# A change to a kernel

A Trainium2 kernel in raw Bass. Each change is traced through the code before it is run; then its result is given, and at the end why.

## The inputs

From the reference program:

~~~python
kernel_name = 'mk_dlrm_tower_d1_rec_r8_282c28'
~~~

The reference program's inputs, by name, type and shape:

~~~text
r_dense_features: float32 [2048, 128]
ids: int32 [2048, 26]
tbl_0: float32 [1250, 128]
tbl_1: float32 [1250, 128]
tbl_2: float32 [125000, 128]
tbl_3: float32 [1000, 128]
tbl_4: float32 [1000, 128]
tbl_5: float32 [1000, 128]
tbl_6: float32 [12500, 128]
tbl_7: float32 [1250, 128]
tbl_8: float32 [1000, 128]
tbl_9: float32 [1250, 128]
tbl_10: float32 [1000, 128]
tbl_11: float32 [1000, 128]
tbl_12: float32 [1250, 128]
tbl_13: float32 [12500, 128]
tbl_14: float32 [1250, 128]
tbl_15: float32 [12500, 128]
tbl_16: float32 [1000, 128]
tbl_17: float32 [1250, 128]
tbl_18: float32 [1000, 128]
tbl_19: float32 [1250, 128]
tbl_20: float32 [12500, 128]
tbl_21: float32 [1000, 128]
tbl_22: float32 [1000, 128]
tbl_23: float32 [12500, 128]
tbl_24: float32 [1250, 128]
tbl_25: float32 [12500, 128]
W_top1: float32 [607, 512]
b_top1: float32 [512]
W_top2: float32 [512, 256]
b_top2: float32 [256]
W_top3: float32 [256, 1]
~~~

## The kernel

This version passes the check below.

~~~python
from contextlib import ExitStack
import numpy as np
import concourse.bass as bass
from concourse import mybir
F32 = mybir.dt.float32
F16 = mybir.dt.float16
BF16 = mybir.dt.bfloat16
I16 = mybir.dt.int16
I32 = mybir.dt.int32
ALU = mybir.AluOpType
ACT = mybir.ActivationFunctionType
B, D, NF = 2048, 128, 27
NE = NF - 1
P = 128
TILES = B // P
SLOTS = 32
NJ = NF - 1
Q, G = 4, P // 4
N1, N2 = 512, 256
VOCAB = [1250, 1250, 125000, 1000, 1000, 1000, 12500, 1250, 1000, 1250, 1000, 1000, 1250, 12500, 1250,
         12500, 1000, 1250, 1000, 1250, 12500, 1000, 1000, 12500, 1250, 12500]
VS = 1000
VC = 8
VPAD = VC * P
NHOT = 8
PER_GROUP = 4
LOOKED = [f for f, v in enumerate(VOCAB) if v == VS][:NHOT]
FETCHED = [f for f in range(NE) if f not in LOOKED]
NFETCH = len(FETCHED)
SLOT_FEATURE = [0] + [f + 1 for f in FETCHED] + [f + 1 for f in LOOKED]
NFIRST = 8
def groups_of(t):
    slots = list(range(1, 1 + NFETCH))
    groups = [slots[a:a + PER_GROUP] for a in range(0, NFETCH, PER_GROUP)]
    if t < 2:
        extra = list(range(1 + NFETCH + NFIRST, NF))
        groups += [extra[a:a + PER_GROUP] for a in range(0, len(extra), PER_GROUP)]
    return groups
GROUPS = [(t, slots) for t in range(TILES) for slots in groups_of(t)]
FIRST = [[t for t, _ in GROUPS].index(t) for t in range(TILES)] + [len(GROUPS)]
PLACES = 13
ROWS_AT = [16 * sum(len(s) for _, s in GROUPS[i % PLACES:i + 1:PLACES]) for i in range(len(GROUPS))]
PER_PAIR = [NFIRST] + [NHOT] * (TILES // 2 - 1)
LOOK_AT = [sum(PER_PAIR[:k]) for k in range(TILES // 2 + 1)]
RING = 4
XT = 4
WIDE = 2 * P
HALVES = 2
ROW = P * NF + SLOTS - NF
BG = G // HALVES
UNITS = 4
UG = G // UNITS
RECTS = []
_at = 0
for _s in range(0, NJ, 3):
    _c = min(3, NJ - _s)
    RECTS.append((_s, _c, min(_s + 3, NJ), _at))
    _at += _c * RECTS[-1][2]
PAIRS = _at
KP = -(-PAIRS // P)
K1, K2 = KP + 1, N1 // P
M1, M2 = N1 // P, N2 // P
LOADS = 5
EARLY = 8
WIDE_PART = 512
DENSE_PARTS = [(j, m) for j in range(EARLY * P // WIDE_PART) for m in range(M1)]
BATCHES = [(t, t + 1) for t in range(0, TILES - 2, 2)] + [(TILES - 2,), (TILES - 1,)]
PARTS = [(0, 1), (2, 3)]
def pair_rows():
    rows = np.full(KP * P, -1, np.int64)
    for s, c, r, off in RECTS:
        for a in range(c):
            for i in range(r):
                j = s + a + 1
                if i < j:
                    x, y = sorted((SLOT_FEATURE[i], SLOT_FEATURE[j]))
                    rows[off + a * r + i] = D + x * NF - x * (x + 1) // 2 + y - x - 1
    return rows
def build(nc, dense_t, ids, ids_hot, tables, hot_tables, w1p, w1a, w1b, b1, w2, b2, w3, out):
    with ExitStack() as ctx:
        def sb(name, shape, dt=F32):
            return ctx.enter_context(nc.sbuf_tensor(name, shape, dt))
        def sem(name):
            return ctx.enter_context(nc.semaphore(name))
        ident = sb("ident", [P, P])
        ids_sb = sb("ids_sb", [P, TILES, NE], I32)
        ids_16 = sb("ids_16", [P, 2, NHOT, WIDE], I16)
        row_of = sb("row_of", [P, VC])
        emb = sb("emb", [P, PLACES, PER_GROUP, D])
        parts = sb("parts", [P, NHOT, 3, VC, D], BF16)
        onehot = sb("onehot", [P, RING, VC, WIDE], BF16)
        xt = sb("xt", [P, XT, ROW])
        stage = emb[:, PLACES - 4:PLACES, :, :].rearrange("p (k c) f d -> p k (c f) d", k=2)
        late = sb("late", [P, NJ * SLOTS + KP * WIDE + M2 * WIDE])
        rest = late[:, 0:2 * VC * D].rearrange("p (k c d) -> p k c d", k=2, c=VC)
        turned = late[:, 0:NJ * SLOTS].rearrange("p (j g) -> p j g", j=NJ)
        pairs_t = late[:, NJ * SLOTS:NJ * SLOTS + KP * WIDE].rearrange("p (c s) -> p c s", c=KP)
        h2 = late[:, NJ * SLOTS + KP * WIDE:].rearrange("p (m s) -> p m s", m=M2)
        dense_sb = sb("dense_sb", [P, B])
        pairs = sb("pairs", [P, 2, KP * P])
        h1 = sb("h1", [P, M1, WIDE])
        y_sb = sb("y_sb", [1, 2, WIDE])
        w1_sb = sb("w1_sb", [P, K1, N1])
        w1b_sb = h1[:, 0:N1 // WIDE, :].rearrange("p m s -> p (m s)")
        dense_1 = sb("dense_1", [P, M1, EARLY * P])
        w2_sb = sb("w2_sb", [P, K2, N2])
        w3_sb = sb("w3_sb", [P, M2])
        b1_sb = sb("b1_sb", [P, M1])
        b2_sb = sb("b2_sb", [P, M2])
        p_fetch = ctx.enter_context(nc.psum_tensor("p_fetch", [P, 2, PER_GROUP, P], F32))
        p_hot = ctx.enter_context(nc.psum_tensor("p_hot", [P, 2, 512], F32))
        pgram = ctx.enter_context(nc.psum_tensor("pgram", [P, HALVES, 512], F32))
        pmix = ctx.enter_context(nc.psum_tensor("pmix", [P, 512], F32))
        ph1 = ctx.enter_context(nc.psum_tensor("ph1", [P, 512], F32))
        ppairs = pmix[:, 0:KP * P].rearrange("p (k s) -> p k s", k=KP)
        s_zero = sem("s_zero")
        s_ident = sem("s_ident")
        s_row_of = sem("s_row_of")
        s_pads = sem("s_pads")
        s_ids = [sem("s_ids_first"), sem("s_ids_rest")]
        s_ids_hot = [sem(f"s_ids_hot{k}") for k in range(2)]
        s_dense = sem("s_dense")
        s_weights = sem("s_weights")
        s_w1ab = sem("s_w1ab")
        s_w1 = sem("s_w1")
        s_part_1 = sem("s_part_1")
        s_dense_1 = sem("s_dense_1")
        s_added = sem("s_added")
        s_stage = [sem(f"s_stage{k}") for k in range(2)]
        s_part = [sem(f"s_part{k}") for k in range(3)]
        s_rest = sem("s_rest")
        s_hot = sem("s_hot")
        s_looked = sem("s_looked")
        s_rows = [sem(f"s_rows{k}") for k in range(PLACES)]
        s_turned = sem("s_turned")
        s_x_fetch = sem("s_x_fetch")
        s_x_hot = sem("s_x_hot")
        s_x_dense = sem("s_x_dense")
        s_gram = sem("s_gram")
        s_flip = sem("s_flip")
        s_pick = [sem("s_pick_dve"), sem("s_pick_act")]
        s_pp = sem("s_pp")
        s_pe = sem("s_pe")
        s_l1 = sem("s_l1")
        s_r1 = sem("s_r1")
        s_l2 = sem("s_l2")
        s_r2 = sem("s_r2")
        s_l3 = sem("s_l3")
        s_y = sem("s_y")
        s_out = [sem("s_out0"), sem("s_out1")]
        block = ctx.enter_context(nc.Block())
        def wait(eng, s, value):
            if value > 0:
                eng.wait_ge(s, value)
        def features(t, first, n):
            rows = xt[:, t % XT, 0:P * NF].rearrange("p (g q f) -> p q g f", q=Q, f=NF)
            return rows[:, :, :, first:first + n]
        def pairs_bank(t):
            return ppairs if t < TILES - 1 else p_fetch[:, len(GROUPS) % 2, 0:KP, :]
        last_ph1 = [p_hot[:, 1, 0:P], p_fetch[:, (len(GROUPS) - 1) % 2, 0, :], p_hot[:, 0, 0:P], ph1[:, 0:P]]
        last_ph2 = [pgram[:, m, 0:P] for m in range(M2)]
        def layer1_bank(b, part):
            return p_hot[:, 0, :] if part == 1 and b == len(BATCHES) - 2 else ph1
        def width(b):
            return P * len(BATCHES[b])
        @block.sync
        def _(sp):
            def load_ids_hot(k):
                if k >= 2:
                    sp.wait_ge(s_hot, LOOK_AT[k - 1])
                sp.dma_start(ids_16[:, k % 2, :, :].rearrange("p n s -> p (n s)"),
                             ids_hot[k:k + 1, :].partition_broadcast(P)).then_inc(s_ids_hot[k % 2], 16)
            def load_table(n):
                if n >= 2:
                    sp.wait_ge(s_rest, n - 1)
                sp.dma_start(stage[:, n % 2, :, :],
                             hot_tables[n].rearrange("(p c) d -> p c d", c=VC)).then_inc(s_stage[n % 2], 16)
            def store(b):
                sp.wait_ge(s_y, b + 1)
                first = P * BATCHES[b][0]
                sp.dma_start(out[first:first + width(b), :].rearrange("s o -> o s"),
                             y_sb[:, b % 2, 0:width(b)]).then_inc(s_out[b % 2], 16)
            sp.dma_start(ids_sb[:, 0, :], ids[:, 0, :]).then_inc(s_ids[0], 16)
            load_table(0)
            load_ids_hot(0)
            load_table(1)
            sp.dma_start(w1_sb[:, KP, :], w1a).then_inc(s_w1ab, 16)
            sp.dma_start(w1b_sb, w1b).then_inc(s_w1ab, 16)
            sp.dma_start(dense_sb[:], dense_t).then_inc(s_dense, 16)
            sp.dma_start(ids_sb[:, 1:TILES, :], ids[:, 1:TILES, :]).then_inc(s_ids[1], 16)
            load_table(2)
            load_table(3)
            load_ids_hot(1)
            for n in range(4, NHOT):
                load_table(n)
            loads = [(w1_sb[:, 0:KP, :], w1p.rearrange("(c p) n -> p c n", p=P)),
                     (w2_sb[:], w2.rearrange("(c p) n -> p c n", p=P)),
                     (w3_sb[:], w3), (b1_sb[:], b1), (b2_sb[:], b2)]
            assert len(loads) == LOADS
            for dst, src in loads:
                sp.dma_start(dst, src).then_inc(s_weights, 16)
            for k in range(2, TILES // 2):
                load_ids_hot(k)
                if k >= 4:
                    store(k - 4)
            for b in range(TILES // 2 - 4, len(BATCHES)):
                store(b)
            for k in range(2):
                sp.wait_ge(s_out[k], 16 * len(BATCHES[k::2]))
        @block.gpsimd
        def _(pool):
            pool.memset(ident[:], 0.0).then_inc(s_zero, 1)
            pool.iota(row_of[:], pattern=[[1, VC]], base=0, channel_multiplier=VC,
                      allow_small_or_imprecise_dtypes=True).then_inc(s_row_of, 1)
            pool.wait_ge(s_zero, 1)
            pool.affine_select(out=ident[:], in_=ident[:], compare_op=ALU.not_equal, fill=1.0, base=0,
                               pattern=[[-1, P]], channel_multiplier=1).then_inc(s_ident, 1)
            def gather(i):
                t, slots = GROUPS[i]
                if i >= PLACES:
                    pool.wait_ge(s_turned, i - PLACES + 1)
                if i == PLACES - 4:
                    pool.wait_ge(s_rest, NHOT)
                for n, slot in enumerate(slots):
                    f = SLOT_FEATURE[slot] - 1
                    pool.indirect_dma_start(
                        out=emb[:, i % PLACES, n, :], out_offset=None, in_=tables[f],
                        in_offset=bass.IndirectOffsetOnAxis(ap=ids_sb[:, t, f:f + 1], axis=0),
                    ).then_inc(s_rows[i % PLACES], 16)
            pool.wait_ge(s_ids[0], 16)
            for i in range(FIRST[1]):
                gather(i)
            pool.wait_ge(s_ids[1], 16)
            for i in range(FIRST[1], len(GROUPS)):
                gather(i)
        @block.tensor
        def _(pe):
            def turn(t, g):
                i = FIRST[t] + g
                pe.wait_ge(s_rows[i % PLACES], ROWS_AT[i])
                wait(pe, s_x_fetch, i - 1)
                for n in range(len(GROUPS[i][1])):
                    last = pe.transpose(p_fetch[:, i % 2, n, :], emb[:, i % PLACES, n, :], ident[:])
                last.then_inc(s_turned, 1)
            def look(k, table, halves=(0, 1)):
                at = LOOK_AT[k] + table
                if 0 in halves:
                    wait(pe, s_x_hot, at - 1)
                    pe.wait_ge(s_hot, at + 1)
                    if k < 2:
                        pe.wait_ge(s_part[2], table + 1)
                products = [(part, v) for part in range(3) for v in range(VC)]
                for half in halves:
                    for part, v in products[12 * half:12 * half + 12]:
                        last = pe.matmul(p_hot[:, at % 2, 0:WIDE], parts[:, table, part, v, :], onehot[:, at % RING, v, :],
                                         start=((part, v) == products[0]), stop=((part, v) == products[-1]))
                if 1 in halves:
                    last.then_inc(s_looked, 1)
            def gram(t, u):
                half = u * HALVES // UNITS
                if u == 0:
                    pe.wait_ge(s_x_fetch, FIRST[t + 1])
                    pe.wait_ge(s_x_hot, LOOK_AT[t // 2 + 1])
                    pe.wait_ge(s_x_dense, t + 1)
                wait(pe, s_flip, HALVES * (t - 1) + half + 1)
                for c in range(u * UG - half * BG, (u + 1) * UG - half * BG):
                    for q in range(Q):
                        first = ((half * BG + c) * Q + q) * NF
                        last = pe.matmul(pgram[SLOTS * q:SLOTS * q + SLOTS, half, c * NJ:c * NJ + NJ],
                                         xt[:, t % XT, first:first + SLOTS], xt[:, t % XT, first + 1:first + NF],
                                         start=True, stop=True)
                last.then_inc(s_gram, 1)
            def turn_pairs(t, b):
                for s in s_pick:
                    pe.wait_ge(s, t + 1)
                wait(pe, s_pe, t)
                if t == 0:
                    pe.wait_ge(s_dense_1, len(DENSE_PARTS))
                if t < TILES - 1:
                    wait(pe, s_y, b)
                else:
                    pe.wait_ge(s_x_fetch, len(GROUPS))
                for c in range(KP):
                    last = pe.transpose(pairs_bank(t)[:, c, :], pairs[:, t % 2, bass.ts(c, P)], ident[:])
                last.then_inc(s_pp, 1)
            def dense_part(i):
                j, m = DENSE_PARTS[i]
                if i == 0:
                    pe.wait_ge(s_dense, 16)
                    pe.wait_ge(s_w1, 1)
                wait(pe, s_dense_1, i - 1)
                pe.matmul((ph1, pmix)[i % 2][:, :], w1_sb[:, KP, bass.ts(m, P)],
                          dense_sb[:, WIDE_PART * j:WIDE_PART * (j + 1)], start=True, stop=True).then_inc(s_part_1, 1)
            def layer1(b, part):
                n = width(b)
                chunks = K1 if BATCHES[b][0] >= EARLY else KP
                pe.wait_ge(s_pe, BATCHES[b][-1] + 1)
                if b < len(BATCHES) - 2 or part == 0:
                    wait(pe, s_r1, 2 * b + part)
                else:
                    pe.wait_ge(s_x_hot, LOOK_AT[-1])
                if (b, part) == (0, 0):
                    pe.wait_ge(s_weights, 16 * LOADS)
                    pe.wait_ge(s_dense_1, len(DENSE_PARTS))
                for at, m in enumerate(PARTS[part]):
                    for c in range(chunks):
                        rhs = pairs_t[:, c, 0:n] if c < KP else dense_sb[:, P * BATCHES[b][0]:P * BATCHES[b][0] + n]
                        last = pe.matmul(layer1_bank(b, part)[:, at * n:at * n + n], w1_sb[:, c, bass.ts(m, P)], rhs,
                                         start=(c == 0), stop=(c == chunks - 1))
                last.then_inc(s_l1, 1)
            def layer2(b):
                n = width(b)
                wait(pe, s_y, b)
                for m in range(M2):
                    for c in range(K2):
                        if m == 0 and c % 2 == 0:
                            pe.wait_ge(s_r1, 2 * b + c // 2 + 1)
                        last = pe.matmul(pmix[:, m * n:m * n + n], w2_sb[:, c, bass.ts(m, P)], h1[:, c, 0:n],
                                         start=(c == 0), stop=(c == K2 - 1))
                last.then_inc(s_l2, 1)
            def layer3(b):
                n = width(b)
                pe.wait_ge(s_r2, b + 1)
                for c in range(M2):
                    last = pe.matmul(pmix[0:1, 0:n], w3_sb[:, c:c + 1], h2[:, c, 0:n], start=(c == 0),
                                     stop=(c == M2 - 1))
                last.then_inc(s_l3, 1)
            def last_layer1_dense():
                pe.wait_ge(s_x_fetch, len(GROUPS))
                pe.wait_ge(s_x_hot, LOOK_AT[-1])
                pe.wait_ge(s_r1, 2 * len(BATCHES) - 2)
                for m in range(M1):
                    pe.matmul(last_ph1[m], w1_sb[:, KP, bass.ts(m, P)], dense_sb[:, B - P:B], start=True, stop=False)
            def last_layers():
                b = len(BATCHES) - 1
                pe.wait_ge(s_pe, TILES)
                for m in range(M1):
                    for c in range(KP):
                        last = pe.matmul(last_ph1[m], w1_sb[:, c, bass.ts(m, P)], pairs_t[:, c, 0:P], start=False,
                                         stop=(c == KP - 1))
                    last.then_inc(s_l1, 1)
                for s in s_pick:
                    pe.wait_ge(s, TILES)
                for m in range(M2):
                    for c in range(K2):
                        if m == 0:
                            pe.wait_ge(s_r1, 2 * b + c + 1)
                        last = pe.matmul(last_ph2[m], w2_sb[:, c, bass.ts(m, P)], h1[:, c, 0:P], start=(c == 0),
                                         stop=(c == K2 - 1))
                    last.then_inc(s_l2, 1)
                pe.wait_ge(s_y, b)
                for c in range(M2):
                    pe.wait_ge(s_r2, b + c + 1)
                    last = pe.matmul(pmix[0:1, 0:P], w3_sb[:, c:c + 1], h2[:, c, 0:P], start=(c == 0), stop=(c == M2 - 1))
                last.then_inc(s_l3, 1)
            pe.wait_ge(s_ident, 1)
            for g in range(FIRST[1]):
                if g < NFIRST:
                    look(0, g)
                turn(0, g)
                dense_part(g)
            for table in range(FIRST[1], NFIRST):
                look(0, table)
                dense_part(table)
            pe.wait_ge(s_pads, 3)
            for t in range(1, TILES - 1):
                k = (t + 1) // 2
                if t % 2 == 1:
                    look(k, 0)
                    turn(t, 0)
                    gram(t - 1, 0)
                    look(k, 1, (0,))
                    gram(t - 1, 1)
                    look(k, 1, (1,))
                    turn(t, 1)
                    gram(t - 1, 2)
                    if t >= 3:
                        layer1((t - 3) // 2, 0)
                    turn(t, 2)
                    gram(t - 1, 3)
                    look(k, 2)
                    turn(t, 3)
                    if t >= 3:
                        layer1((t - 3) // 2, 1)
                    look(k, 3)
                    for g in range(4, FIRST[t + 1] - FIRST[t]):
                        turn(t, g)
                else:
                    look(k, 4)
                    turn(t, 0)
                    gram(t - 1, 0)
                    look(k, 5, (0,))
                    gram(t - 1, 1)
                    look(k, 5, (1,))
                    turn(t, 1)
                    gram(t - 1, 2)
                    if t >= 4:
                        layer2(t // 2 - 2)
                    gram(t - 1, 3)
                    turn(t, 2)
                    if t >= 4:
                        layer3(t // 2 - 2)
                    look(k, 6)
                    turn(t, 3)
                    turn_pairs(t - 2, t // 2 - 1)
                    look(k, 7)
                    turn_pairs(t - 1, t // 2 - 1)
                    turn(t, 4)
            t = TILES - 1
            pair, one, two = len(BATCHES) - 3, len(BATCHES) - 2, len(BATCHES) - 1
            turn(t, 0)
            gram(t - 1, 0)
            gram(t - 1, 1)
            layer1(pair, 0)
            turn(t, 1)
            gram(t - 1, 2)
            gram(t - 1, 3)
            layer1(pair, 1)
            turn(t, 2)
            layer2(pair)
            turn(t, 3)
            layer3(pair)
            turn_pairs(t - 1, one)
            layer1(one, 0)
            layer1(one, 1)
            layer2(one)
            turn(t, 4)
            for u in range(UNITS):
                gram(t, u)
            last_layer1_dense()
            layer3(one)
            turn_pairs(t, two)
            last_layers()
        def pick(eng, copy, t, rects, engine):
            eng.wait_ge(s_flip, HALVES * (t + 1))
            wait(eng, s_pp, t - 1)
            for s, c, r, off in rects:
                last = copy(pairs[:, t % 2, off:off + c * r].rearrange("p (c r) -> p c r", c=c),
                            turned[:, s:s + c, 0:r])
            last.then_inc(s_pick[engine], 1)
        @block.vector
        def _(dve):
            def copy(dst, src):
                return dve.tensor_copy(dst, src)
            def first_rest(n):
                dve.wait_ge(s_part[0], n + 1)
                if n >= 2:
                    dve.wait_ge(s_part[2], n - 1)
                dve.tensor_tensor(rest[:, n % 2, :, :], stage[:, n % 2, :, :],
                                  parts[:, n, 0, :, :], ALU.subtract).then_inc(s_rest, 1)
            def last_part(n):
                dve.wait_ge(s_part[1], n + 1)
                dve.tensor_tensor(parts[:, n, 2, :, :], rest[:, n % 2, :, :],
                                  parts[:, n, 1, :, :], ALU.subtract).then_inc(s_part[2], 1)
            def make_hot(k, table):
                at = LOOK_AT[k] + table
                if table == 0:
                    dve.wait_ge(s_ids_hot[k % 2], 16 * (k // 2 + 1))
                wait(dve, s_looked, at - RING + 1)
                for v in range(VC):
                    last = dve.tensor_scalar(onehot[:, at % RING, v, :], ids_16[:, k % 2, table, :], row_of[:, v:v + 1],
                                             None, ALU.is_equal)
                last.then_inc(s_hot, 1)
            def make_hot_until(at, end):
                for n in range(at, min(end, LOOK_AT[-1])):
                    k = [n < a for a in LOOK_AT].index(True) - 1
                    make_hot(k, n - LOOK_AT[k])
                return max(at, min(end, LOOK_AT[-1]))
            def flip(t):
                dve.wait_ge(s_gram, UNITS * (t + 1))
                for s in s_pick:
                    wait(dve, s, t)
                dve.transpose(turned.rearrange("p j (b c) -> p j b c", b=HALVES),
                              pgram[:, :, 0:BG * NJ].rearrange("p b (c j) -> p j b c", c=BG)).then_inc(s_flip, HALVES)
            def add_dense(b, part):
                dve.wait_ge(s_l1, 2 * b + part + 1)
                both = ph1[:, 0:2 * WIDE].rearrange("p (m s) -> p m s", m=2)
                dve.tensor_tensor(both, both, dense_1[:, PARTS[part][0]:PARTS[part][1] + 1, WIDE * b:WIDE * (b + 1)],
                                  ALU.add).then_inc(s_added, 1)
            def relu2(b):
                n = width(b)
                dve.wait_ge(s_l2, b + 1)
                wait(dve, s_l3, b)
                for m in range(M2):
                    last = dve.tensor_scalar(h2[:, m, 0:n], pmix[:, m * n:m * n + n], b2_sb[:, m:m + 1], 0.0,
                                             ALU.add, ALU.max)
                last.then_inc(s_r2, 1)
            def put_y(b):
                dve.wait_ge(s_l3, b + 1)
                wait(dve, s_out[b % 2], 16 * (b // 2))
                copy(y_sb[:, b % 2, 0:width(b)], pmix[0:1, 0:width(b)]).then_inc(s_y, 1)
            dve.memset(xt[:, :, P * NF:ROW], 0.0).then_inc(s_pads, 1)
            for k in range(2):
                dve.memset(pairs[:, k, PAIRS:KP * P], 0.0).then_inc(s_pads, 1)
            dve.wait_ge(s_row_of, 1)
            first_rest(0)
            last_part(0)
            make_hot(0, 0)
            first_rest(1)
            dve.wait_ge(s_w1ab, 32)
            dve.tensor_tensor(w1_sb[:, KP, :], w1_sb[:, KP, :], w1b_sb, ALU.add).then_inc(s_w1, 1)
            for n in range(1, NHOT):
                if n + 1 < NHOT:
                    first_rest(n + 1)
                last_part(n)
                make_hot_until(n, n + 1)
            made = make_hot_until(NHOT, NFIRST + RING)
            dve.wait_ge(s_part[2], NHOT)
            for t in range(1, TILES):
                made = make_hot_until(made, made + 1)
                made = make_hot_until(made, made + 1)
                if t % 2 == 0 and t >= 4:
                    relu2(t // 2 - 2)
                flip(t - 1)
                pick(dve, copy, t - 1, RECTS[0::2], 0)
                if t % 2 == 0 and t >= 4:
                    put_y(t // 2 - 2)
                early = t % 2 == 1 and 3 <= t < EARLY + 3
                if early:
                    add_dense((t - 3) // 2, 0)
                made = make_hot_until(made, made + 1)
                if early:
                    add_dense((t - 3) // 2, 1)
                made = make_hot_until(made, made + 1)
            t = TILES - 1
            pair, one, two = len(BATCHES) - 3, len(BATCHES) - 2, len(BATCHES) - 1
            relu2(pair)
            put_y(pair)
            relu2(one)
            flip(t)
            pick(dve, copy, t, RECTS[0::2], 0)
            put_y(one)
            dve.wait_ge(s_l3, two)
            for m in range(M2):
                dve.wait_ge(s_l2, two + m + 1)
                dve.tensor_scalar(h2[:, m, 0:P], last_ph2[m], b2_sb[:, m:m + 1], 0.0, ALU.add, ALU.max).then_inc(s_r2, 1)
            put_y(two)
        @block.scalar
        def _(act):
            def copy(dst, src):
                return act.activation(dst, src, ACT.Copy)
            def round_table(n):
                act.wait_ge(s_stage[n % 2], 16 * (n // 2 + 1))
                copy(parts[:, n, 0, :, :], stage[:, n % 2, :, :]).then_inc(s_part[0], 1)
            def round_rest(n):
                act.wait_ge(s_rest, n + 1)
                copy(parts[:, n, 1, :, :], rest[:, n % 2, :, :]).then_inc(s_part[1], 1)
            def free_x(t):
                wait(act, s_gram, UNITS * (t - XT + 1))
            def copy_dense(t):
                if t == 0:
                    act.wait_ge(s_dense, 16)
                free_x(t)
                copy(features(t, 0, 1)[:, :, :, 0], dense_sb[:, bass.ts(t, P)].rearrange("p (q g) -> p q g", q=Q)
                     ).then_inc(s_x_dense, 1)
            def copy_fetch(t, g):
                i = FIRST[t] + g
                act.wait_ge(s_turned, i + 1)
                if g == 0:
                    free_x(t)
                slots = GROUPS[i][1]
                copy(features(t, slots[0], len(slots)),
                     p_fetch[:, i % 2, 0:len(slots), :].rearrange("p f (q g) -> p q g f", q=Q)).then_inc(s_x_fetch, 1)
            def copy_hot(k, table):
                at = LOOK_AT[k] + table
                act.wait_ge(s_looked, at + 1)
                if table == 0:
                    free_x(2 * k + 1)
                t = 2 * k % XT
                rows = xt[:, t:t + 2, 0:P * NF].rearrange("p t (g q f) -> p t q g f", q=Q, f=NF)
                copy(rows[:, :, :, :, 1 + NFETCH + table],
                     p_hot[:, at % 2, 0:WIDE].rearrange("p (t q g) -> p t q g", t=2, q=Q)).then_inc(s_x_hot, 1)
            def copy_pairs(t):
                act.wait_ge(s_pp, t + 1)
                b = [t in tiles for tiles in BATCHES].index(True)
                wait(act, s_l1, 2 * b)
                at = P * (t - BATCHES[b][0])
                copy(pairs_t[:, :, at:at + P], pairs_bank(t)).then_inc(s_pe, 1)
            def copy_dense_part(i):
                j, m = DENSE_PARTS[i]
                act.wait_ge(s_part_1, i + 1)
                copy(dense_1[:, m, WIDE_PART * j:WIDE_PART * (j + 1)], (ph1, pmix)[i % 2][:, :]).then_inc(s_dense_1, 1)
            def relu1(b, part):
                n = width(b)
                if BATCHES[b][0] < EARLY:
                    act.wait_ge(s_added, 2 * b + part + 1)
                else:
                    act.wait_ge(s_l1, 2 * b + part + 1)
                wait(act, s_l2, b)
                for at, m in enumerate(PARTS[part]):
                    last = act.activation(h1[:, m, 0:n], layer1_bank(b, part)[:, at * n:at * n + n], ACT.Relu,
                                          bias=b1_sb[:, m:m + 1])
                last.then_inc(s_r1, 1)
            round_table(0)
            round_rest(0)
            round_table(1)
            for n in range(1, NHOT):
                if n + 1 < NHOT:
                    round_table(n + 1)
                round_rest(n)
                if n == 2:
                    copy_dense(0)
                if n >= 2:
                    if n - 2 < NFIRST:
                        copy_hot(0, n - 2)
                    if n - 2 < FIRST[1]:
                        copy_fetch(0, n - 2)
                    copy_dense_part(n - 2)
            for table in range(NHOT - 2, NFIRST):
                copy_hot(0, table)
                copy_dense_part(table)
            copy_dense(1)
            for t in range(1, TILES - 1):
                k = (t + 1) // 2
                if t % 2 == 1:
                    copy_hot(k, 0)
                    copy_fetch(t, 0)
                    copy_hot(k, 1)
                    copy_fetch(t, 1)
                    copy_dense(t + 1)
                    pick(act, copy, t - 1, RECTS[1::2], 1)
                    copy_fetch(t, 2)
                    if t >= 3:
                        relu1((t - 3) // 2, 0)
                    copy_hot(k, 2)
                    copy_fetch(t, 3)
                    if t >= 3:
                        relu1((t - 3) // 2, 1)
                    copy_hot(k, 3)
                    for g in range(4, FIRST[t + 1] - FIRST[t]):
                        copy_fetch(t, g)
                else:
                    copy_hot(k, 4)
                    copy_fetch(t, 0)
                    copy_hot(k, 5)
                    copy_fetch(t, 1)
                    copy_dense(t + 1)
                    copy_fetch(t, 2)
                    pick(act, copy, t - 1, RECTS[1::2], 1)
                    copy_hot(k, 6)
                    copy_fetch(t, 3)
                    copy_pairs(t - 2)
                    copy_hot(k, 7)
                    copy_pairs(t - 1)
                    copy_fetch(t, 4)
            t = TILES - 1
            pair, one, two = len(BATCHES) - 3, len(BATCHES) - 2, len(BATCHES) - 1
            copy_fetch(t, 0)
            pick(act, copy, t - 1, RECTS[1::2], 1)
            relu1(pair, 0)
            copy_fetch(t, 1)
            relu1(pair, 1)
            copy_fetch(t, 2)
            copy_fetch(t, 3)
            copy_pairs(t - 1)
            relu1(one, 0)
            relu1(one, 1)
            copy_fetch(t, 4)
            pick(act, copy, t, RECTS[1::2], 1)
            copy_pairs(t)
            act.wait_ge(s_l2, two)
            for m in range(M1):
                act.wait_ge(s_l1, 2 * two + m + 1)
                act.activation(h1[:, m, 0:P], last_ph1[m], ACT.Relu, bias=b1_sb[:, m:m + 1]).then_inc(s_r1, 1)
def kernel(**inputs):
    import concourse.bacc as bacc
    from concourse.bass_utils import run_bass_kernel_spmd
    w1 = np.asarray(inputs["W_top1"])
    rows = pair_rows()
    w1p = np.zeros((KP * P, N1), w1.dtype)
    w1p[rows >= 0] = w1[rows[rows >= 0]]
    ids = np.asarray(inputs["ids"])
    arrays = {
        "dense_t": np.asarray(inputs["r_dense_features"]).T,
        "ids": ids.reshape(TILES, P, NE).transpose(1, 0, 2),
        "ids_hot": ids[:, LOOKED].astype(np.int16).reshape(TILES // 2, WIDE, NHOT).transpose(0, 2, 1)
                   .reshape(TILES // 2, NHOT * WIDE),
        **{f"tbl_{f}": inputs[f"tbl_{f}"] for f in FETCHED},
        **{f"tbl_{f}": np.pad(np.asarray(inputs[f"tbl_{f}"]), ((0, VPAD - VS), (0, 0))) for f in LOOKED},
        "w1p": w1p, "w1a": w1[0:D], "w1b": w1[w1.shape[0] - D:],
        "b1": np.asarray(inputs["b_top1"]).reshape(M1, P).T,
        "w2": inputs["W_top2"], "b2": np.asarray(inputs["b_top2"]).reshape(M2, P).T,
        "w3": np.asarray(inputs["W_top3"]).reshape(M2, P).T,
    }
    arrays = {n: np.ascontiguousarray(a) for n, a in arrays.items()}
    nc = bacc.Bacc("TRN2", target_bir_lowering=False, num_devices=1)
    aps = {n: nc.dram_tensor(n, a.shape, mybir.dt.from_np(a.dtype), kind="ExternalInput").ap()
           for n, a in arrays.items()}
    out = nc.dram_tensor("out", (B, 1), F32, kind="ExternalOutput").ap()
    build(nc, aps["dense_t"], aps["ids"], aps["ids_hot"], {f: aps[f"tbl_{f}"] for f in range(NE)},
          [aps[f"tbl_{f}"] for f in LOOKED], aps["w1p"], aps["w1a"], aps["w1b"], aps["b1"], aps["w2"], aps["b2"],
          aps["w3"], out)
    return run_bass_kernel_spmd(nc, [arrays], core_ids=[0]).results[0]["out"]
~~~

## The check

Each version is built for the chip and then run in the instruction-level simulator with its race detector on. The run must end, and the outputs must be finite and agree with the reference within bounds. A version can fail by a data race, a semaphore race, a deadlock, NaN or inf, wrong values, a read of memory that it has not written, or a refusal by the build. The simulator fills memory that was never written with NaN and refuses most reads of bytes that still belong to an earlier tile.

## Change 1, to the kernel above

~~~diff
--- before.py
+++ after.py
@@ -43,6 +43,7 @@
 PER_PAIR = [NFIRST] + [NHOT] * (TILES // 2 - 1)
 LOOK_AT = [sum(PER_PAIR[:k]) for k in range(TILES // 2 + 1)]
 RING = 4
+VH = VC // 2
 XT = 4
 WIDE = 2 * P
 HALVES = 2
@@ -119,7 +120,7 @@
         s_pads = sem("s_pads")
         s_ids = [sem("s_ids_first"), sem("s_ids_rest")]
         s_ids_hot = [sem(f"s_ids_hot{k}") for k in range(2)]
-        s_dense = sem("s_dense")
+        s_dense = [sem("s_dense_first"), sem("s_dense_rest")]
         s_weights = sem("s_weights")
         s_w1ab = sem("s_w1ab")
         s_w1 = sem("s_w1")
@@ -167,7 +168,7 @@
         def _(sp):
             def load_ids_hot(k):
                 if k >= 2:
-                    sp.wait_ge(s_hot, LOOK_AT[k - 1])
+                    sp.wait_ge(s_hot, 2 * LOOK_AT[k - 1])
                 sp.dma_start(ids_16[:, k % 2, :, :].rearrange("p n s -> p (n s)"),
                              ids_hot[k:k + 1, :].partition_broadcast(P)).then_inc(s_ids_hot[k % 2], 16)
             def load_table(n):
@@ -175,6 +176,8 @@
                     sp.wait_ge(s_rest, n - 1)
                 sp.dma_start(stage[:, n % 2, :, :],
                              hot_tables[n].rearrange("(p c) d -> p c d", c=VC)).then_inc(s_stage[n % 2], 16)
+            def load_dense(half):
+                sp.dma_start(dense_sb[:, bass.ts(half, B // 2)], dense_t[:, bass.ts(half, B // 2)]).then_inc(s_dense[half], 16)
             def store(b):
                 sp.wait_ge(s_y, b + 1)
                 first = P * BATCHES[b][0]
@@ -186,12 +189,15 @@
             load_table(1)
             sp.dma_start(w1_sb[:, KP, :], w1a).then_inc(s_w1ab, 16)
             sp.dma_start(w1b_sb, w1b).then_inc(s_w1ab, 16)
-            sp.dma_start(dense_sb[:], dense_t).then_inc(s_dense, 16)
+            load_table(2)
             sp.dma_start(ids_sb[:, 1:TILES, :], ids[:, 1:TILES, :]).then_inc(s_ids[1], 16)
-            load_table(2)
             load_table(3)
+            load_dense(0)
+            load_table(4)
             load_ids_hot(1)
-            for n in range(4, NHOT):
+            load_table(5)
+            load_dense(1)
+            for n in range(6, NHOT):
                 load_table(n)
             loads = [(w1_sb[:, 0:KP, :], w1p.rearrange("(c p) n -> p c n", p=P)),
                      (w2_sb[:], w2.rearrange("(c p) n -> p c n", p=P)),
@@ -244,18 +250,20 @@
                 last.then_inc(s_turned, 1)
             def look(k, table, halves=(0, 1)):
                 at = LOOK_AT[k] + table
-                if 0 in halves:
-                    wait(pe, s_x_hot, at - 1)
-                    pe.wait_ge(s_hot, at + 1)
-                    if k < 2:
-                        pe.wait_ge(s_part[2], table + 1)
-                products = [(part, v) for part in range(3) for v in range(VC)]
                 for half in halves:
-                    for part, v in products[12 * half:12 * half + 12]:
-                        last = pe.matmul(p_hot[:, at % 2, 0:WIDE], parts[:, table, part, v, :], onehot[:, at % RING, v, :],
-                                         start=((part, v) == products[0]), stop=((part, v) == products[-1]))
-                if 1 in halves:
-                    last.then_inc(s_looked, 1)
+                    if half == 0:
+                        wait(pe, s_x_hot, at - 1)
+                    if k == 0 or half == 0:
+                        pe.wait_ge(s_hot, 2 * at + 1 + half if k == 0 else 2 * at + 2)
+                    for part in range(3):
+                        if k == 0 and half == 0 or k == 1 and half == 0 and part == 2:
+                            pe.wait_ge(s_part[part], table + 1)
+                        for v in range(half * VH, half * VH + VH):
+                            last = pe.matmul(p_hot[:, at % 2, 0:WIDE], parts[:, table, part, v, :], onehot[:, at % RING, v, :],
+                                             start=(half == 0 and part == 0 and v == 0),
+                                             stop=(half == 1 and part == 2 and v == VC - 1))
+                    if half == 1:
+                        last.then_inc(s_looked, 1)
             def gram(t, u):
                 half = u * HALVES // UNITS
                 if u == 0:
@@ -286,7 +294,7 @@
             def dense_part(i):
                 j, m = DENSE_PARTS[i]
                 if i == 0:
-                    pe.wait_ge(s_dense, 16)
+                    pe.wait_ge(s_dense[0], 16)
                     pe.wait_ge(s_w1, 1)
                 wait(pe, s_dense_1, i - 1)
                 pe.matmul((ph1, pmix)[i % 2][:, :], w1_sb[:, KP, bass.ts(m, P)],
@@ -339,6 +347,7 @@
                         last = pe.matmul(last_ph1[m], w1_sb[:, c, bass.ts(m, P)], pairs_t[:, c, 0:P], start=False,
                                          stop=(c == KP - 1))
                     last.then_inc(s_l1, 1)
+                layer3(b - 1)
                 for s in s_pick:
                     pe.wait_ge(s, TILES)
                 for m in range(M2):
@@ -358,10 +367,13 @@
                 if g < NFIRST:
                     look(0, g)
                 turn(0, g)
-                dense_part(g)
+                if g >= 2:
+                    dense_part(g - 2)
             for table in range(FIRST[1], NFIRST):
                 look(0, table)
-                dense_part(table)
+                dense_part(table - 2)
+            for i in range(NFIRST - 2, len(DENSE_PARTS)):
+                dense_part(i)
             pe.wait_ge(s_pads, 3)
             for t in range(1, TILES - 1):
                 k = (t + 1) // 2
@@ -420,16 +432,15 @@
             layer2(pair)
             turn(t, 3)
             layer3(pair)
+            turn(t, 4)
             turn_pairs(t - 1, one)
+            for u in range(UNITS):
+                gram(t, u)
             layer1(one, 0)
             layer1(one, 1)
+            turn_pairs(t, two)
             layer2(one)
-            turn(t, 4)
-            for u in range(UNITS):
-                gram(t, u)
             last_layer1_dense()
-            layer3(one)
-            turn_pairs(t, two)
             last_layers()
         def pick(eng, copy, t, rects, engine):
             eng.wait_ge(s_flip, HALVES * (t + 1))
@@ -452,15 +463,17 @@
                 dve.wait_ge(s_part[1], n + 1)
                 dve.tensor_tensor(parts[:, n, 2, :, :], rest[:, n % 2, :, :],
                                   parts[:, n, 1, :, :], ALU.subtract).then_inc(s_part[2], 1)
-            def make_hot(k, table):
+            def make_hot(k, table, halves=(0, 1)):
                 at = LOOK_AT[k] + table
-                if table == 0:
-                    dve.wait_ge(s_ids_hot[k % 2], 16 * (k // 2 + 1))
-                wait(dve, s_looked, at - RING + 1)
-                for v in range(VC):
-                    last = dve.tensor_scalar(onehot[:, at % RING, v, :], ids_16[:, k % 2, table, :], row_of[:, v:v + 1],
-                                             None, ALU.is_equal)
-                last.then_inc(s_hot, 1)
+                if 0 in halves:
+                    if table == 0:
+                        dve.wait_ge(s_ids_hot[k % 2], 16 * (k // 2 + 1))
+                    wait(dve, s_looked, at - RING + 1)
+                for half in halves:
+                    for v in range(half * VH, half * VH + VH):
+                        last = dve.tensor_scalar(onehot[:, at % RING, v, :], ids_16[:, k % 2, table, :], row_of[:, v:v + 1],
+                                                 None, ALU.is_equal)
+                    last.then_inc(s_hot, 1)
             def make_hot_until(at, end):
                 for n in range(at, min(end, LOOK_AT[-1])):
                     k = [n < a for a in LOOK_AT].index(True) - 1
@@ -493,17 +506,20 @@
             for k in range(2):
                 dve.memset(pairs[:, k, PAIRS:KP * P], 0.0).then_inc(s_pads, 1)
             dve.wait_ge(s_row_of, 1)
-            first_rest(0)
-            last_part(0)
-            make_hot(0, 0)
-            first_rest(1)
+            for n in range(2):
+                first_rest(n)
+                make_hot(0, n, (0,))
+                last_part(n)
+                make_hot(0, n, (1,))
             dve.wait_ge(s_w1ab, 32)
             dve.tensor_tensor(w1_sb[:, KP, :], w1_sb[:, KP, :], w1b_sb, ALU.add).then_inc(s_w1, 1)
-            for n in range(1, NHOT):
+            first_rest(2)
+            for n in range(2, NHOT):
                 if n + 1 < NHOT:
                     first_rest(n + 1)
+                make_hot(0, n, (0,))
                 last_part(n)
-                make_hot_until(n, n + 1)
+                make_hot(0, n, (1,))
             made = make_hot_until(NHOT, NFIRST + RING)
             dve.wait_ge(s_part[2], NHOT)
             for t in range(1, TILES):
@@ -526,9 +542,9 @@
             pair, one, two = len(BATCHES) - 3, len(BATCHES) - 2, len(BATCHES) - 1
             relu2(pair)
             put_y(pair)
-            relu2(one)
             flip(t)
             pick(dve, copy, t, RECTS[0::2], 0)
+            relu2(one)
             put_y(one)
             dve.wait_ge(s_l3, two)
             for m in range(M2):
@@ -548,8 +564,8 @@
             def free_x(t):
                 wait(act, s_gram, UNITS * (t - XT + 1))
             def copy_dense(t):
-                if t == 0:
-                    act.wait_ge(s_dense, 16)
+                if t % (TILES // 2) == 0:
+                    act.wait_ge(s_dense[2 * t // TILES], 16)
                 free_x(t)
                 copy(features(t, 0, 1)[:, :, :, 0], dense_sb[:, bass.ts(t, P)].rearrange("p (q g) -> p q g", q=Q)
                      ).then_inc(s_x_dense, 1)
@@ -591,24 +607,27 @@
                     last = act.activation(h1[:, m, 0:n], layer1_bank(b, part)[:, at * n:at * n + n], ACT.Relu,
                                           bias=b1_sb[:, m:m + 1])
                 last.then_inc(s_r1, 1)
-            round_table(0)
-            round_rest(0)
-            round_table(1)
-            for n in range(1, NHOT):
+            for n in range(2):
+                round_table(n)
+                round_rest(n)
+            round_table(2)
+            for n in range(2, NHOT):
                 if n + 1 < NHOT:
                     round_table(n + 1)
                 round_rest(n)
                 if n == 2:
                     copy_dense(0)
-                if n >= 2:
-                    if n - 2 < NFIRST:
-                        copy_hot(0, n - 2)
-                    if n - 2 < FIRST[1]:
-                        copy_fetch(0, n - 2)
-                    copy_dense_part(n - 2)
+                g = n - 2
+                copy_hot(0, g)
+                if g < FIRST[1]:
+                    copy_fetch(0, g)
+                if g >= 2:
+                    copy_dense_part(g - 2)
             for table in range(NHOT - 2, NFIRST):
                 copy_hot(0, table)
-                copy_dense_part(table)
+                copy_dense_part(table - 2)
+            for i in range(NFIRST - 2, len(DENSE_PARTS)):
+                copy_dense_part(i)
             copy_dense(1)
             for t in range(1, TILES - 1):
                 k = (t + 1) // 2
@@ -652,11 +671,11 @@
             relu1(pair, 1)
             copy_fetch(t, 2)
             copy_fetch(t, 3)
+            copy_fetch(t, 4)
             copy_pairs(t - 1)
+            pick(act, copy, t, RECTS[1::2], 1)
             relu1(one, 0)
             relu1(one, 1)
-            copy_fetch(t, 4)
-            pick(act, copy, t, RECTS[1::2], 1)
             copy_pairs(t)
             act.wait_ge(s_l2, two)
             for m in range(M1):
~~~

### Trace

1. Hunks in order.
- `VH = 4`. `s_dense` becomes two semaphores, and `dense_sb` is loaded in halves of 1024 columns.
- `load_ids_hot` waits for `2 * LOOK_AT[k - 1]`.
- The SP load order changes.
- `look` runs half-major over v, with `s_part` waits and doubled `s_hot` values.
- `dense_part` waits on `s_dense[0]` and is issued two trips later. The ACT copies move likewise.
- `make_hot` increments `s_hot` once per half. The DVE and ACT prologues are reordered.
- Tails: PE moves `turn(t, 4)`, `gram`, `turn_pairs(t, two)`, `layer2(one)` and `layer3(one)`. DVE moves `relu2(one)` after the last pick. ACT moves `copy_fetch(t, 4)` and `pick` earlier.

2. Constants. Twelve vocabularies equal 1000 and eight are looked up, so NFETCH = 18. That gives 5 groups per tile (4, 4, 4, 4, 2) and 80 in all; the extra groups are empty. FIRST[1] = 5. PAIRS = 3·(3+6+…+24) + 2·26 = 376, so KP = 3 and K1 = 4. DENSE_PARTS has 8 entries. There are 9 batches: pair = 6, one = 7, two = 8.

3. Dense halves. `dense_part` reads columns 512j to 512j+511 with j = 0, 1, all inside the first 1024, which `s_dense[0]` covers. `copy_dense` waits at t = 0 on index 0 and at t = 8 on index 1. PE reads the second half in `layer1` from batch 4 (tiles 8, 9) with no direct wait on `s_dense[1]`. Is it ordered? `layer1(4, ·)` waits `s_pe` ≥ 10. ACT increments that in `copy_pairs(9)`, long after `copy_dense(8)` (issued in trip t = 7) made ACT wait for 16. The chain DMA → ACT wait → `s_pe` → PE orders the read; `last_layer1_dense` comes later still.

4. `s_hot` counts. Each lookup adds 2. With k = 0, half 0 waits 2·at+1 and half 1 waits 2·at+2. For at = 7 those are 15 and 16, which DVE issues in that order. With k > 0 the first half waits 2·at+2, so a split `look(k, 1, (1,))` needs no further wait. `load_ids_hot(2)` waits 2·LOOK_AT[1] = 16, meaning all eight readers of ids slot 0 are done. Only DVE increments this semaphore. Reuse of a `onehot` slot is guarded by `s_looked` ≥ at−3 under `0 in halves`, before either half is written.

5. `look` operands. On k = 0, half 0 waits `s_part[0..2]` ≥ table+1 before each part, so half 1 inherits them. On k = 1 part 2 waits again, and parts 0 and 1 are covered from k = 0. `start` is set only on (half 0, part 0, v 0) and `stop` on (half 1, part 2, v 7). When a `gram` runs between halves, it writes `pgram`, another bank, so its start flags leave the `p_hot` group alone. For an id exactly one (p, v) matches, and its three parts still add in the order 0, 1, 2 with zeros elsewhere, so the sum is unchanged.

6. Prologue cycle? SP: `load_table(2)` needs `s_rest` 1, `load_table(3)` needs 2, then `load_dense(0)`, and `load_table(4)` needs 3.
- DVE: `first_rest(0)` needs `s_part[0]` 1, and `last_part(0)` needs `s_part[1]` 1. ACT issues `round_table(0), round_rest(0), round_table(1), round_rest(1), round_table(2)`, which alternates correctly with them.
- The `s_w1ab` wait of 32 depends on DMAs issued before `load_table(2)`.
- `first_rest(3)` needs `round_table(3)`, which ACT issues first in trip n = 2, before `round_rest(2)`.

ACT n = 2 waits on `load_dense(0)`, which needs only `s_rest` 2, and on `look(0, 0)`, which needs `s_hot` 2. General trip n: `copy_hot(0, n-2)` needs DVE trip n−2, whose `first_rest(n-1)` needs `round_table(n-1)` from ACT trip n−2. No edge points forward.

7. Shared buffers there. `first_rest(n)` rewrites `rest[n % 2]` after `s_part[2]` ≥ n−1; `last_part(n-2)` itself waited for `round_rest(n-2)`, so both readers are finished. `load_table(n)` waits `s_rest` n−1, after both readers of the stage slot. Stage overlays emb places 9 to 12; `gather(9)` still waits `s_rest` 8.

8. Delayed `dense_part`. PE issues parts 0, 1, 2 at g = 2, 3, 4, parts 3, 4, 5 after tables 5, 6, 7, then 6 and 7. ACT copies 0 at n = 4, 1 at 5, 2 at 6, 3 at 7, then 4 to 7. `dense_part(4)` follows `look(0, 6)` and needs `s_dense_1` 3, produced at ACT n = 6 with no later PE work required. `dense_part(7)` needs 6. All eight parts are issued, and `turn_pairs(0, ·)` waits for 8 before touching pmix.

9. Tail up to the last Gram. `turn(15, 4)`, i = 79, waits `s_x_fetch` 78, met by `copy_fetch(15, 2)`. `turn_pairs(14, 7)` writes pmix after `s_y` 7, from `put_y(6)`. `gram(15, ·)` needs `s_x_fetch` 80; ACT now runs `copy_fetch(15, 4)` before `copy_pairs(14)`, so it arrives. It also needs `s_flip` 29 and 30, both given by `flip(14)`. `flip(15)` needs `s_gram` 64 and both picks at 15. ACT's `pick(15)` blocks on `s_flip` 32 before `relu1(7, 0)`, but PE issues the Gram before `layer1(7, ·)`, so no cycle forms.

10. Does `turn_pairs(15, 8)` or `layer2(7)` overwrite live PSUM? The former writes `p_fetch` bank 0, freed by `s_x_fetch` 80. It also waits `s_pe` 15, so `copy_pairs(14)` has left pmix before `layer2(7)` writes there. `copy_pairs(15)` overwrites `pairs_t` after `s_l1` 16, which means both `layer1(7, ·)` have finished reading it. `relu1(7, ·)` waits `s_l2` 7 before rewriting h1.

11. `last_layer1_dense` waits `s_r1` 16, freeing ph1 and `p_hot` bank 0; counts 64 and 80 free `p_hot` bank 1 and `p_fetch` bank 1. Nothing else starts a group in those banks before the accumulating matmuls. `layer3(7)` then waits `s_r2` 8. DVE's `relu2(7)` follows `pick(15)` and needs `s_l2` 8 and `s_l3` 7, both available; its pmix reads are complete before `layer3(7)` overwrites. `put_y(7)` needs `s_l3` 8.

12. Final layer. ACT waits `s_l2` 8 before rewriting h1, so `layer2(7)` has read it. PE's final layer 2 writes `pgram` after both picks reach 16, hence after `flip(15)`. DVE rewrites h2 after `s_l3` 8, so `layer3(7)` has read it. The last matmul waits `s_y` 8, protecting pmix from `put_y(7)`; `s_r2` 9 and 10 come from the two DVE steps. `put_y(8)` needs `s_out[0]` 64, from the four stores 0, 2, 4, 6. Each wait has a producer.

13. Legality. The new DMAs are plain fp32 slices of 128 partitions by 1024 columns; no memory grows, and two of the named semaphores replace one. The Trainium skill's completion rule for DMA (full 16 means landed) is respected, since each dense half has its own semaphore.

14. Weighing. No fault was found. The riskiest new access is the last-tile `copy_pairs(15)` into `pairs_t` alongside the moved `layer1(one, ·)`, closed by `wait(act, s_l1, 2 * b)` with value 16. The second dense half on PE is closed through `s_pe`. The forecast is a pass.

Verdict before the run: it passes the check (chance of passing: 88 in 100).

### Result

The version passed the check. It also gave the right result on a Trainium2 chip.

## Why change 1 passed

A near version failed with a semaphore race:

~~~text
SemaphoreRace: SP (I-69) increments semaphore 108:s_dense from 16 to 32 and is not ordered after Activation (I-6675)'s wait for it >= 16, which can be met by SP (I-63) (incremented it to 16) and also by this update: on hardware the wait may pass after either.
~~~

From that version to this one:

~~~diff
--- before.py
+++ after.py
@@ -121,5 +121,5 @@
         s_ids = [sem("s_ids_first"), sem("s_ids_rest")]
         s_ids_hot = [sem(f"s_ids_hot{k}") for k in range(2)]
-        s_dense = sem("s_dense")
+        s_dense = [sem("s_dense_first"), sem("s_dense_rest")]
         s_weights = sem("s_weights")
         s_w1ab = sem("s_w1ab")
@@ -178,5 +178,5 @@
                              hot_tables[n].rearrange("(p c) d -> p c d", c=VC)).then_inc(s_stage[n % 2], 16)
             def load_dense(half):
-                sp.dma_start(dense_sb[:, bass.ts(half, B // 2)], dense_t[:, bass.ts(half, B // 2)]).then_inc(s_dense, 16)
+                sp.dma_start(dense_sb[:, bass.ts(half, B // 2)], dense_t[:, bass.ts(half, B // 2)]).then_inc(s_dense[half], 16)
             def store(b):
                 sp.wait_ge(s_y, b + 1)
@@ -295,5 +295,5 @@
                 j, m = DENSE_PARTS[i]
                 if i == 0:
-                    pe.wait_ge(s_dense, 16)
+                    pe.wait_ge(s_dense[0], 16)
                     pe.wait_ge(s_w1, 1)
                 wait(pe, s_dense_1, i - 1)
@@ -566,5 +566,5 @@
             def copy_dense(t):
                 if t % (TILES // 2) == 0:
-                    act.wait_ge(s_dense, 16 if t == 0 else 32)
+                    act.wait_ge(s_dense[2 * t // TILES], 16)
                 free_x(t)
                 copy(features(t, 0, 1)[:, :, :, 0], dense_sb[:, bass.ts(t, P)].rearrange("p (q g) -> p q g", q=Q)
~~~

`dense_sb` now arrives in two DMAs, and ACT and PE need the first half before the second is known to have landed. `s_dense[half]` gives each DMA its own count, so 16 means exactly that half.

In the near version both DMAs incremented one `s_dense`. The message says SP I-69, which takes it from 16 to 32, is not ordered after Activation I-6675's wait for 16. That wait is likely the one in `copy_dense(0)`, and I-69 the second `load_dense`.

Nothing before I-69 supplies that order, or an order after the completion of I-63, which would also do. `load_table(5)` waits `s_rest` 4, which comes from `first_rest(3)`. That needs `round_table(3)`, and ACT issues it in trip n = 2 ahead of `copy_dense(0)`. PE's wait for 16 read the same semaphore.

The rule is in the message, and the Trainium skill's DMA page gives the hardware reason: up to 16 engines count independently, so two DMAs in flight can together fill 16 before the first has landed. A stale first half on a chip was not run.

The original kernel also used one `s_dense`, but a single DMA incremented it. PE's later reads of the second half are closed by `s_pe` ≥ 10 in `layer1(4, ·)`, which follows `copy_dense(8)`'s wait on index 1.

The trace in hindsight. The forecast was right. Step 13 holds the deciding fact, that "each dense half has its own semaphore", and step 3 shows that each reader waits on the right one or is ordered through `s_pe`. Neither step asked whether the second load could start before ACT's first wait passed, and step 14 named `copy_pairs(15)` as the riskiest access instead.

One false count: step 2 says "Twelve vocabularies equal 1000". The list holds ten, and `[:NHOT]` keeps eight, so NFETCH = 18 stands.

The pass agrees with the traced closure of the prologue waits, the delayed `dense_part` and the moved tail.

To carry over. When one DMA is split into two that may be in flight together, check that a wait for the first part's 16 cannot be met by the second part's increments: either separate semaphores, or an order from that wait, or from the first part's completion, to the second issue.
